# A change to a kernel

A Trainium2 kernel in Tile for eight cores. Each change is traced through the code before it is run; then its result is given, and at the end why.

## The inputs

From the reference program:

~~~python
kernel_name = 'mk_macaron_d2_jaxref_r8_ea7215'
~~~

The reference program's inputs, by name, type and shape, before any split over the cores:

~~~text
L0_attn_x: bfloat16 [8, 512, 128]
L0_attn_Wq: bfloat16 [128, 128]
L0_attn_Wk: bfloat16 [128, 128]
L0_attn_Wv: bfloat16 [128, 128]
L0_attn_Wo: bfloat16 [128, 128]
L0_attn_bo: bfloat16 [128]
L0_ffn_Wr: bfloat16 [128, 32]
L0_ffn_br: bfloat16 [32]
L0_ffn_Wg_s: bfloat16 [128, 64]
L0_ffn_bg_s: bfloat16 [64]
L0_ffn_Wu_s: bfloat16 [128, 64]
L0_ffn_bu_s: bfloat16 [64]
L0_ffn_Wd_s: bfloat16 [64, 128]
L0_ffn_bd_s: bfloat16 [128]
L0_ffn_Wg: bfloat16 [32, 128, 64]
L0_ffn_bg: bfloat16 [32, 64]
L0_ffn_Wu: bfloat16 [32, 128, 64]
L0_ffn_bu: bfloat16 [32, 64]
L0_ffn_Wd: bfloat16 [32, 64, 128]
L0_ffn_bd: bfloat16 [32, 128]
L1_attn_w_qkv: bfloat16 [128, 384]
L1_attn_w_out: bfloat16 [128, 128]
L1_attn_b_out: bfloat16 [128]
L1_attn_gamma: bfloat16 [128]
L1_attn_beta: bfloat16 [128]
L1_ffn_W1: bfloat16 [8, 128, 512]
L1_ffn_b1: bfloat16 [8, 512]
L1_ffn_W2: bfloat16 [8, 512, 128]
L1_ffn_b2: bfloat16 [8, 128]
L1_ffn_Wr: bfloat16 [128, 8]
L1_ffn_br: bfloat16 [8]
~~~

## The kernel

This version passes the check below.

~~~python
from contextlib import nullcontext
import concourse.bass as bass
from concourse import mybir
F32 = mybir.dt.float32
BF = mybir.dt.bfloat16
I32 = mybir.dt.int32
ACT = mybir.ActivationFunctionType
ALU = mybir.AluOpType
AX = mybir.AxisListType
NT = 4
T = 512
TH = 256
STAGES = 6
RS8 = 0.35355339059327373
SMAX = 64.0
LAG = 3
SPEC = 8
def input_shard_spec():
    return {"L0_attn_x": (("core_a", "core_b", "hbm"), None, None)}
def kernel(tc, ins, outs):
    nc = tc.nc
    out = outs[0]
    row = lambda ap: ap.rearrange("(o e) -> o e", o=1)
    with (
        tc.sbuf_pool(name="const", bufs=1) as cp,
        tc.sbuf_pool(name="work", bufs=2) as wp,
        tc.psum_pool(name="pbig", bufs=3) as pbig,
        tc.psum_pool(name="pacc", bufs=1) as pacc,
        tc.psum_pool(name="pmisc", bufs=1) as pmisc,
        tc.tile_pool(name="dram", bufs=2, space=bass.MemoryType.DRAM) as dp,
    ):
        xb = cp.tile([128, NT, 128], BF, name="xb")
        xsrc = ins["L0_attn_x"][0].rearrange("(t p) d -> p t d", p=128)
        nc.sync.dma_start(out=xb[:, 0:2, :], in_=xsrc[:, 0:2, :])
        nc.scalar.dma_start(out=xb[:, 2:4, :], in_=xsrc[:, 2:4, :])
        junk = cp.tile([1, 1], F32, name="junk")
        junk0 = cp.tile([1, 1], F32, name="junk0")
        nc.vector.memset(junk0[:], 0.0)
        nc.scalar.activation(out=junk[:], in_=junk0[:], func=ACT.Silu)
        wr = cp.tile([128, 32], BF, name="wr")
        br = cp.tile([1, 32], BF, name="br")
        wg = cp.tile([128, 33, 64], BF, name="wg")
        wu = cp.tile([128, 33, 64], BF, name="wu")
        wd = cp.tile([128, 17, 128], BF, name="wd")
        bd = cp.tile([33, 128], BF, name="bd")
        def ld0(q):
            nc.sync.dma_start(out=wg[:, 8 * q:8 * q + 8, :], in_=ins["L0_ffn_Wg"][8 * q:8 * q + 8].rearrange("e h i -> h e i"))
            nc.scalar.dma_start(out=wu[:, 8 * q:8 * q + 8, :], in_=ins["L0_ffn_Wu"][8 * q:8 * q + 8].rearrange("e h i -> h e i"))
        def ld0d(q):
            nc.sync.dma_start(out=wd[:, 4 * q:4 * q + 4, :], in_=ins["L0_ffn_Wd"][8 * q:8 * q + 8].rearrange("(p e) i d -> (e i) p d", e=2))
        nc.sync.dma_start(out=wr[:], in_=ins["L0_ffn_Wr"][:, :])
        nc.scalar.dma_start(out=br[:], in_=row(ins["L0_ffn_br"][:]))
        wgp = cp.tile([128, 33, 64], BF, name="wgp")
        wup = cp.tile([128, 33, 64], BF, name="wup")
        ld0(0)
        for i, (w, nme) in enumerate(((wgp, "bg"), (wup, "bu"))):
            (nc.sync, nc.scalar)[i].dma_start(out=w[127:128, 0:32, :], in_=ins["L0_ffn_" + nme].rearrange("(o e) i -> o e i", o=1))
            nc.sync.dma_start(out=w[127:128, 32, :], in_=row(ins["L0_ffn_" + nme + "_s"][:]))
        ld0(1)
        ld0d(0)
        ld0(2)
        ld0(3)
        ld0d(1)
        nc.sync.dma_start(out=bd[0:32, :], in_=ins["L0_ffn_bd"][:, :])
        nc.sync.dma_start(out=bd[32:33, :], in_=row(ins["L0_ffn_bd_s"][:]))
        nc.sync.dma_start(out=wg[:, 32, :], in_=ins["L0_ffn_Wg_s"][:, :])
        nc.sync.dma_start(out=wu[:, 32, :], in_=ins["L0_ffn_Wu_s"][:, :])
        ld0d(2)
        ld0d(3)
        nc.sync.dma_start(out=wd[0:64, 16, :], in_=ins["L0_ffn_Wd_s"][:, :])
        wqk_raw = cp.tile([128, 4, 128], BF, name="wqk_raw")
        for i, nme in enumerate(["Wq", "Wk", "Wv", "Wo"]):
            nc.sync.dma_start(out=wqk_raw[:, i, :], in_=ins["L0_attn_" + nme][:, :])
        wv0, wo0 = wqk_raw[:, 2, :], wqk_raw[:, 3, :]
        bo0 = cp.tile([1, 128], BF, name="bo0")
        nc.sync.dma_start(out=bo0[:], in_=row(ins["L0_attn_bo"][:]))
        w1 = cp.tile([128, 8, 512], BF, name="w1")
        w1r = cp.tile([128, 8, 512], BF, name="w1r")
        w1p = w1
        w2 = cp.tile([128, 8, 4, 128], BF, name="w2")
        wr1 = cp.tile([128, 8], BF, name="wr1")
        wr1r = cp.tile([128, 8], BF, name="wr1r")
        wr1p = cp.tile([128, 8], BF, name="wr1p")
        b2 = cp.tile([8, 128], BF, name="b2")
        wqkv1 = cp.tile([128, 384], BF, name="wqkv1")
        qkv4 = wqkv1.rearrange("p (g j c d) -> p g j c d", g=4, j=4, c=3)
        wv1 = cp.tile([128, 16, 8], BF, name="wv1")
        wo1 = cp.tile([128, 128], BF, name="wo1")
        bo1 = cp.tile([1, 128], BF, name="bo1")
        gam = cp.tile([128, 128], BF, name="gam")
        bet = cp.tile([128, 128], BF, name="bet")
        identf = cp.tile([128, 128], F32, name="identf")
        mk = cp.tile([128, 16, 8], BF, name="mk")
        zz = cp.tile([128, 128], BF, name="zz")
        wqp = cp.tile([128, 2, 4, 4, 32], BF, name="wqp")
        wqp1 = cp.tile([128, 2, 4, 4, 32], BF, name="wqp1")
        qkc = cp.tile([128, 3], F32, name="qkc")
        ti = cp.tile([128, 3, 4, 8], F32, name="ti")
        pts = [cp.tile([128, 4, 2, 16, 32], BF, name="pts%d" % i) for i in range(3)]
        sel8 = cp.tile([8, 8, 128], BF, name="sel8")
        ident = cp.tile([128, 128], BF, name="ident")
        lmat = cp.tile([128, 128], BF, name="lmat")
        e127 = cp.tile([1, 128], BF, name="e127")
        ones = cp.tile([128, 128], BF, name="ones")
        zer = cp.tile([1, 128], BF, name="zer")
        mhalf = cp.tile([128, 2, 1], F32, name="mhalf")
        nc.vector.memset(ones[:], 1.0)
        nc.gpsimd.affine_select(out=ident[:], in_=ones[:], pattern=[[-1, 128]], base=0, channel_multiplier=1,
                                compare_op=ALU.is_equal, fill=0.0)
        nc.gpsimd.affine_select(out=lmat[:], in_=ident[:], pattern=[[0, 128]], base=127, channel_multiplier=-1,
                                compare_op=ALU.is_gt, fill=-1.0)
        nc.vector.memset(lmat[:, 127:128], 0.0)
        nc.vector.memset(e127[:], 0.0)
        nc.vector.memset(e127[:, 127:128], 1.0)
        nc.vector.memset(mhalf[:], -0.5)
        nc.vector.memset(zer[:], 0.0)
        x = [cp.tile([128, 2, 128], F32, name="x%d" % h) for h in range(2)]
        xnf = [cp.tile([128, 2, 128], BF, name="xnf%d" % h) for h in range(2)]
        for h in range(2):
            nc.vector.memset(xnf[h][:, :, 127:128], 1.0)
        def w_tile(shape, dt, name, h, bufs=1):
            return wp.tile(shape, dt, tag="%s_%d" % (name, h), name="%s_%d" % (name, h), bufs=bufs)
        pows = []
        wbs = []
        def stats(src, h):
            st = w_tile([128, 2, 6], F32, "st", h)
            mv = w_tile([128, 2, 2], F32, "mv", h)
            rs = w_tile([128, 2, 1], F32, "rs", h)
            for t in range(2):
                nc.vector.bn_stats(out=st[:, t, :], in_=src[:, t, :])
            for t in range(2):
                nc.vector.bn_aggr(out=mv[:, t, :], in_=st[:, t, :])
            nc.vector.tensor_scalar(out=rs[:], in0=mv[:, :, 1:2], scalar1=1e-5, scalar2=None, op0=ALU.add)
            pows.append(nc.gpsimd.tensor_tensor(out=rs[:], in0=rs[:], in1=mhalf[:], op=ALU.pow))
            return mv, rs
        def ln(src, w, h, perm=False):
            mv, rs = stats(src, h)
            xn = w_tile([128, 2, 128], BF, "xn", h) if w == 128 else xnf[h]
            tp = pmisc.tile([128, 2, 128], BF, tag="misc", name="tp")
            xT = w_tile([128, TH], BF, "xT", h)
            for t in range(2):
                nc.vector.tensor_scalar(out=xn[:, t, 0:w], in0=src[:, t, 0:w], scalar1=mv[:, t, 0:1], scalar2=rs[:, t, 0:1],
                                        op0=ALU.subtract, op1=ALU.mult)
                nc.tensor.transpose(tp[:, t, :], xn[:, t, :], ident[:])
            nc.scalar.copy(out=xT[:], in_=tp[:].rearrange("p t d -> p (t d)"))
            if not perm:
                return xn, xT
            xq = w_tile([128, TH], BF, "xq", h)
            nc.vector.tensor_copy(out=xq[:].rearrange("p (b a r) -> p b a r", b=4, a=4),
                                  in_=tp[:].rearrange("p t d -> p (t d)").rearrange("p (r a b) -> p b a r", a=4, b=4))
            return xn, xT, xq
        def zero_acc(ps, r):
            nc.tensor.matmul(ps, lhsT=zer[:], rhs=r, start=True, stop=False, skip_group_check=True)
        def mm(o, l, r):
            nc.tensor.matmul(o, lhsT=l, rhs=r, start=False, stop=False, skip_group_check=True)
        wrp = cp.tile([128, 2, 32], BF, name="wrp")
        def prep0(q):
            n = 8 if q < 4 else 1
            s = slice(8 * q, 8 * q + n)
            ps = pbig.tile([128, 2, 8, 64], F32, tag="big", name="pw")
            for i, w in enumerate((wg, wu)):
                nc.tensor.matmul(ps[:, i, 0:n].rearrange("p e i -> p (e i)"), lhsT=lmat[:], rhs=w[:, s, :].rearrange("p e i -> p (e i)"), start=True, stop=True)
            nc.scalar.copy(out=wgp[0:127, s, :], in_=ps[0:127, 0, 0:n])
            nc.scalar.copy(out=wup[0:127, s, :], in_=ps[0:127, 1, 0:n])
        def prepr():
            ps = pmisc.tile([128, 32], F32, tag="misc", name="pr")
            nc.tensor.matmul(ps[:], lhsT=lmat[:], rhs=wr[:], start=True, stop=False)
            nc.tensor.matmul(ps[:], lhsT=e127[:], rhs=br[:], start=False, stop=True)
            nc.vector.tensor_copy(out=wrp[:, 0, :], in_=ps[:])
            nc.vector.tensor_tensor(out=wrp[:, 1, :], in0=ps[:], in1=wrp[:, 0, :], op=ALU.subtract)
        def router0(xTs, h):
            n = len(xTs)
            tag = h if n == 1 else 2
            lg = pmisc.tile([128, 2 * n, 32], F32, tag="misc", name="lg")
            for t in range(2 * n):
                for i in range(2):
                    nc.tensor.matmul(lg[:, t, :], lhsT=xTs[t // 2][:, t % 2 * 128:(t % 2 + 1) * 128], rhs=wrp[:, i, :], start=i == 0, stop=i == 1)
            lgs = w_tile([128, 2 * n, 32], F32, "lgs", tag)
            aff = w_tile([128, 2 * n, 32], F32, "aff", tag)
            msk = w_tile([128, 2 * n, 32], F32, "msk", tag)
            m8 = w_tile([128, 2 * n, 8], F32, "m8", tag)
            ww = w_tile([128, 2 * n, 33], BF, "ww", tag)
            sm = w_tile([128, 2 * n, 1], F32, "sm", tag)
            nc.scalar.activation(out=aff[:], in_=lg[:], func=ACT.Tanh, scale=0.5)
            nc.vector.tensor_copy(out=lgs[:], in_=lg[:])
            for t in range(2 * n):
                nc.vector.max(out=m8[:, t, :], in_=lgs[:, t, :])
            nc.vector.tensor_tensor(out=msk[:], in0=lgs[:], in1=m8[:, :, 7:8].to_broadcast([128, 2 * n, 32]), op=ALU.is_ge)
            nc.vector.scalar_tensor_tensor(out=aff[:], in0=aff[:], scalar=1.0, in1=msk[:], op0=ALU.add, op1=ALU.mult)
            nc.vector.reduce_sum(out=sm[:], in_=aff[:], axis=AX.X)
            nc.vector.tensor_scalar(out=sm[:], in0=sm[:], scalar1=2e-9, scalar2=None, op0=ALU.add)
            nc.vector.reciprocal(out=sm[:], in_=sm[:])
            nc.vector.memset(ww[:, :, 32:33], 0.5)
            nc.vector.scalar_tensor_tensor(out=ww[:, :, 0:32], in0=aff[:], scalar=0.5, in1=sm[:].to_broadcast([128, 2 * n, 32]),
                                           op0=ALU.mult, op1=ALU.mult)
            wtp = pmisc.tile([33, 2 * n, 128], BF, tag="misc", name="wtp")
            for t in range(2 * n):
                nc.tensor.transpose(wtp[:, t, :], ww[:, t, :], ident[:])
            res = []
            for i in range(n):
                wT = w_tile([33, TH], BF, "wT", h + i)
                nc.vector.tensor_copy(out=wT[:], in_=wtp[:, 2 * i:2 * i + 2].rearrange("p t d -> p (t d)"))
                wsc = dp.tile([32, TH], BF, tag="wsc%d" % (h + i), name="wsc")
                nc.sync.dma_start(out=wsc[:], in_=wT[0:32, :])
                wb = w_tile([128, 16, TH], BF, "wb", h + i)
                for q in range(2):
                    for e in range(2):
                        wbs.append(nc.sync.dma_start(out=wb[64 * e:64 * e + 64, 8 * q:8 * q + 8, :],
                                                     in_=wsc[:].rearrange("(p e) (o t) -> e o p t", e=2, o=1)[e, :, 8 * q:8 * q + 8, :].to_broadcast([64, 8, TH])))
                res.append((xTs[i], wT, wb))
            return res
        def ffn0_pre(src, h):
            return router0([ln(src, 127, h)[1]], h)[0]
        def ffn0_main(src, h, pre, last, pe_after=None, act_after=None):
            xT, wT, wb = pre
            acc = pacc.tile([128, 2, 128], F32, tag="acc", name="acc")
            hs = [None] * 9
            def up(q):
                P, n = (128, 2) if q < 8 else (64, 1)
                gu = pbig.tile([128, 2, 2, TH], F32, tag="big", name="gu")
                with (tc.issue_after(pe_after) if pe_after is not None else nullcontext()):
                    for i, w in enumerate((wgp, wup)):
                        for j in range(n):
                            l = w[:, 4 * q + 2 * j:4 * q + 2 * j + 2, :].rearrange("p a b -> p (a b)") if q < 8 else w[:, 32, :]
                            nc.tensor.matmul(gu[0:P, i, j, :], lhsT=l, rhs=xT[:], start=True, stop=True)
                s = wp.tile([128, 2, TH], BF, tag="s", name="s", bufs=3)
                hh = wp.tile([128, 2, TH], BF, tag="h", name="h", bufs=9)
                with (tc.issue_after(act_after) if act_after is not None else nullcontext()):
                    nc.scalar.activation(out=s[0:P, 0:n], in_=gu[0:P, 0, 0:n], func=ACT.Silu)
                nc.vector.tensor_tensor(out=hh[0:P, 0:n], in0=gu[0:P, 1, 0:n], in1=s[0:P, 0:n], op=ALU.mult)
                hs[q] = hh
                last["s"] = s
            def down(q):
                P, n = (128, 2) if q < 8 else (64, 1)
                hh = hs[q]
                h2 = wp.tile([128, 2, TH], BF, tag="h2", name="h2", bufs=3)
                if q < 8:
                    eng = nc.vector if q % 3 == 1 else nc.gpsimd
                    r = eng.tensor_tensor(out=h2[:], in0=wb[:, 2 * q:2 * q + 2, :], in1=hh[:], op=ALU.mult)
                    if eng is nc.gpsimd:
                        last["pool"] = r
                else:
                    nc.vector.tensor_scalar(out=h2[0:P, 0], in0=hh[0:P, 0], scalar1=0.5, scalar2=None, op0=ALU.mult)
                for j in range(n):
                    for t in range(2):
                        mm(acc[:, t, :], h2[0:P, j, t * 128:(t + 1) * 128], wd[0:P, 2 * q + j, :])
            order = [0, 1, 2, 3, 4, 5, 6, 8, 7]
            for i in range(9 + LAG):
                if i < 9:
                    up(order[i])
                if i == LAG - 1:
                    zero_acc(acc[:].rearrange("p t d -> p (t d)"), xT[0:1, :])
                    for t in range(2):
                        mm(acc[:, t, :], wT[:, t * 128:(t + 1) * 128], bd[:])
                if i >= LAG:
                    down(order[i - LAG])
                yield
            nc.vector.tensor_tensor(out=x[h][:], in0=acc[:], in1=src, op=ALU.add)
        def vtok(V, xT, wv, h):
            ps = pmisc.tile([128, 2, 128], F32, tag="misc", name="vps")
            for t in range(2):
                nc.tensor.matmul(ps[:, t, :], lhsT=xT[:, t * 128:(t + 1) * 128], rhs=wv, start=True, stop=True)
            nc.vector.tensor_copy(out=V[:, 2 * h:2 * h + 2, :, 0:8], in_=ps[:].rearrange("p t (h d) -> p t h d", h=16))
        def proj(oT, wo, bo):
            ps = pmisc.tile([128, 2, 128], F32, tag="misc", name="ops")
            for t in range(2):
                nc.tensor.matmul(ps[:, t, :], lhsT=oT[:, t * 128:(t + 1) * 128], rhs=wo, start=True, stop=False)
                nc.tensor.matmul(ps[:, t, :], lhsT=ones[0:1, :], rhs=bo[:], start=False, stop=True)
            return ps
        qT0 = cp.tile([128, 4, T], BF, name="qT0")
        kT0 = cp.tile([128, 4, T], BF, name="kT0")
        qv = qT0[:].rearrange("p g (x r) -> p g x r", r=32)
        V0 = cp.tile([128, NT, 16, 9], BF, name="V0")
        V1 = cp.tile([128, NT, 16, 9], BF, name="V1")
        sq = cp.tile([128, 2, 2, 128], F32, name="sq")
        n2 = cp.tile([128, 2, NT, 16], F32, name="n2")
        def attn0_pre(h):
            xn, xT, xq = ln(x[h], 128, h, perm=True)
            yield
            for gp in range(2):
                if gp:
                    yield
                ps = pbig.tile([128, 2, 2, TH], F32, tag="big", name="qk")
                for i, rhs in enumerate((xq, xT)):
                    for j in range(2):
                        nc.tensor.matmul(ps[:, i, j, :], lhsT=wqp[:, i, 2 * gp + j].rearrange("p a b -> p (a b)"), rhs=rhs[:], start=True, stop=True)
                hi = wp.tile([128, 2, 2, TH], BF, tag="hi", name="hi", bufs=2)
                nc.scalar.activation(out=hi[:], in_=ps[:], func=ACT.Identity, bias=qkc[:, 0:1])
                nc.vector.scalar_tensor_tensor(out=qv[:, 2 * gp:2 * gp + 2, :, 16 * h:16 * h + 16], in0=hi[:, 0].rearrange("p j (x r) -> p j x r", r=16),
                                               scalar=qkc[:, 1:2], in1=ps[:, 0].rearrange("p j (x r) -> p j x r", r=16), op0=ALU.mult, op1=ALU.add)
                nc.vector.scalar_tensor_tensor(out=kT0[:, 2 * gp:2 * gp + 2, TH * h:TH * h + TH], in0=hi[:, 1], scalar=qkc[:, 2:3], in1=ps[:, 1],
                                               op0=ALU.mult, op1=ALU.add)
            yield
            vtok(V0, xT, wv0, h)
            qk = pmisc.tile([128, 2, 2, 128], F32, tag="misc", name="qkt")
            for i in range(2):
                for t in range(2):
                    nc.tensor.matmul(qk[:, i, t, :], lhsT=xT[:, t * 128:(t + 1) * 128], rhs=wqk_raw[:, i, :], start=True, stop=True)
            nc.scalar.activation(out=sq[:], in_=qk[:], func=ACT.Square)
            nc.vector.reduce_sum(out=n2[:, :, 2 * h:2 * h + 2, :], in_=sq[:].rearrange("p i t (h d) -> p i t h d", d=8), axis=AX.X)
        def attn0_flag():
            n3 = cp.tile([128, 2, 16], F32, name="n3")
            n4 = cp.tile([16, 2], F32, name="n4")
            n5 = cp.tile([16, 1], BF, name="n5")
            fli = cp.tile([1, 1], I32, name="fli")
            nc.vector.reduce_max(out=n3[:], in_=n2[:].rearrange("p i t h -> p i h t"), axis=AX.X)
            ntp = pmisc.tile([16, 2, 128], F32, tag="misc", name="ntp")
            for i in range(2):
                nc.tensor.transpose(ntp[:, i, :], n3[:, i, :], identf[:])
            nc.vector.reduce_max(out=n4[:], in_=ntp[:], axis=AX.X)
            nc.vector.tensor_tensor(out=n4[:, 0:1], in0=n4[:, 0:1], in1=n4[:, 1:2], op=ALU.mult)
            nc.vector.tensor_scalar(out=n5[:], in0=n4[:, 0:1], scalar1=8.0 * SMAX * SMAX, scalar2=None, op0=ALU.is_le)
            fl = pmisc.tile([1, 1], F32, tag="misc", name="fl")
            nc.tensor.matmul(fl[:], lhsT=n5[:], rhs=ones[0:16, 0:1], start=True, stop=True)
            nc.vector.tensor_copy(out=fli[:], in_=fl[:])
            return nc.values_load(fli[0:1, 0:1], min_val=0, max_val=16)
        units = [(hp, k) for hp in range(8) for k in range(4)]
        exps = []
        def score0(i):
            hp, k = units[i]
            pt = pts[hp % 3]
            sc = pbig.tile([128, 2, 16, 32], F32, tag="big", name="st")
            for u in range(2):
                h = 2 * hp + u
                g, j = h // 4, h % 4
                m = nc.tensor.matmul(sc[:, u, :, 8 * k:32], lhsT=kT0[32 * j:32 * j + 25, g, k * 128:(k + 1) * 128],
                                     rhs=qv[32 * j:32 * j + 25, g, :, 8 * k:32], start=True, stop=True, tile_position=(32 * j, 0))
            a = nc.scalar.activation(out=pt[:, k, :, :, 8 * k:32], in_=sc[:, :, :, 8 * k:32], func=ACT.Exp, scale=RS8)
            dg = pt[:, k, :, :, 8 * k:8 * k + 8]
            nc.gpsimd.affine_select(out=dg, in_=dg, pattern=[[0, 2], [1, 4], [4, 4], [16, 8]], base=0,
                                    channel_multiplier=-1, compare_op=ALU.is_ge, fill=0.0)
            return m, a
        def softmax_fallback(safe):
            with tc.If(safe != 16):
                qn = cp.tile([128, NT, 128], BF, name="qn")
                kg = cp.tile([128, T], BF, name="kg")
                mp = cp.tile([128, NT, 4, 32], BF, name="mp")
                nc.vector.memset(mp[:], 0.0)
                with tc.For_i(0, 4, 1) as g:
                    qg = qT0[:, bass.ds(g, 1), :].rearrange("p o (x t r) -> p (o t) x r", t=4, r=8)
                    nc.vector.tensor_copy(out=qn[:].rearrange("p t (x r) -> p t x r", r=8), in_=qg)
                    nc.vector.tensor_copy(out=kg[:], in_=kT0[:, bass.ds(g, 1), :].rearrange("p o t -> p (o t)"))
                    for t in range(NT):
                        n = (t + 1) * 128
                        for jp in range(2):
                            sc = pbig.tile([128, 2, T], F32, tag="big", name="sc")
                            for u in range(2):
                                j = 2 * jp + u
                                nc.tensor.matmul(sc[:, u, 0:n], lhsT=qn[32 * j:32 * j + 24, t, :],
                                                 rhs=kg[32 * j:32 * j + 24, 0:n], start=True, stop=False, tile_position=(32 * j, 0))
                                nc.tensor.matmul(sc[:, u, n - 128:n], lhsT=mk[:].rearrange("p x r -> p (x r)"), rhs=ident[:], start=False, stop=True)
                            nc.vector.tensor_reduce(out=mp[:, t, 2 * jp:2 * jp + 2, 24:25], in_=sc[:, :, 0:n], axis=AX.X, op=ALU.max, negate=True)
                    mt = pmisc.tile([128, NT, 128], BF, tag="misc", name="mt")
                    for t in range(NT):
                        nc.tensor.transpose(mt[:, t, :], mp[:, t].rearrange("p a b -> p (a b)"), ident[:])
                    nc.vector.tensor_tensor(out=qg, in0=mt[:].rearrange("p t (x r) -> p t x r", r=8), in1=qg, op=ALU.add)
                for i in range(SPEC):
                    score0(i)
        accs0 = [None, None]
        def pv0(i):
            hp, k = units[i]
            pt = pts[hp % 3]
            f = hp // 4
            if i % 16 == 0:
                accs0[f] = pacc.tile([128, 4, 8, 9], F32, tag="acc", name="pv0")
                zero_acc(accs0[f][:].rearrange("p a b c -> p (a b c)"), pt[0:1, 0].rearrange("p u x r -> p (u x r)")[:, 0:288])
            for u in range(2):
                for b in range(4):
                    mm(accs0[f][:, b, 2 * (hp % 4) + u, :], pt[:, k, u, 4 * b:4 * b + 4, :].rearrange("p a r -> p (a r)"), V0[:, k, 2 * hp + u, :])
        def attn0_tail(f):
            o = w_tile([128, 8, 4, 8], BF, "o", f)
            rc = w_tile([128, 4, 8, 1], F32, "rc", f)
            nc.vector.reciprocal(out=rc[:], in_=accs0[f][:, :, :, 8:9])
            nc.vector.tensor_tensor(out=o[:].rearrange("p h b d -> p b h d"), in0=accs0[f][:, :, :, 0:8],
                                    in1=rc[:].to_broadcast([128, 4, 8, 8]), op=ALU.mult)
            oT = w_tile([128, TH], BF, "oT", f)
            nc.vector.transpose(out=oT[:], in_=o[:].rearrange("p h b d -> p (h b d)"))
            ps = proj(oT, wo0, bo0)
            nc.vector.tensor_tensor(out=x[f][:], in0=ps[:], in1=x[f][:], op=ALU.add)
        def ffn1_pre(h):
            xn, xT = ln(x[h], 127, h)
            lg = pmisc.tile([128, 2, 8], F32, tag="misc", name="lg1")
            for t in range(2):
                nc.tensor.matmul(lg[:, t, :], lhsT=xT[:, t * 128:(t + 1) * 128], rhs=wr1p[:], start=True, stop=True)
            ls = w_tile([128, 2, 8], F32, "ls", h)
            m8 = w_tile([128, 2, 8], F32, "m81", h)
            mk8 = w_tile([128, 2, 8], F32, "mk8", h)
            mn8 = w_tile([128, 2, 8], F32, "mn8", h)
            mx = w_tile([128, 2, 1], F32, "mx", h)
            sm = w_tile([128, 2, 1], F32, "sm1", h)
            rr = w_tile([128, 2, 8], BF, "rr", h)
            nc.vector.tensor_copy(out=ls[:], in_=lg[:])
            for t in range(2):
                nc.vector.max(out=m8[:, t, :], in_=ls[:, t, :])
            nc.vector.tensor_tensor(out=mk8[:], in0=ls[:], in1=m8[:, :, 1:2].to_broadcast([128, 2, 8]), op=ALU.is_ge)
            nc.vector.tensor_tensor(out=mk8[:], in0=mk8[:], in1=ls[:], op=ALU.mult)
            nc.vector.reduce_max(out=mx[:], in_=mk8[:], axis=AX.X)
            nc.vector.tensor_tensor(out=mk8[:], in0=mk8[:], in1=mx[:].to_broadcast([128, 2, 8]), op=ALU.subtract)
            nc.scalar.activation(out=mk8[:], in_=mk8[:], func=ACT.Tanh, scale=0.5)
            nc.vector.tensor_scalar(out=mn8[:], in0=mk8[:], scalar1=-1.0, scalar2=1.0, op0=ALU.mult, op1=ALU.add)
            nc.vector.reciprocal(out=mn8[:], in_=mn8[:])
            nc.vector.scalar_tensor_tensor(out=mk8[:], in0=mk8[:], scalar=1.0, in1=mn8[:], op0=ALU.add, op1=ALU.mult)
            nc.vector.reduce_sum(out=sm[:], in_=mk8[:], axis=AX.X)
            nc.vector.reciprocal(out=sm[:], in_=sm[:])
            nc.vector.scalar_tensor_tensor(out=rr[:], in0=mk8[:], scalar=0.5, in1=sm[:].to_broadcast([128, 2, 8]), op0=ALU.mult, op1=ALU.mult)
            rtp = pmisc.tile([8, 2, 128], BF, tag="misc", name="rtp")
            for t in range(2):
                nc.tensor.transpose(rtp[:, t, :], rr[:, t, :], ident[:])
            rT = w_tile([8, TH], BF, "rT", h)
            nc.vector.tensor_copy(out=rT[:], in_=rtp[:].rearrange("p t d -> p (t d)"))
            xss = []
            for ep in range(4):
                rb = pmisc.tile([128, 2, TH], F32, tag="misc", name="rb")
                for u in range(2):
                    nc.tensor.matmul(rb[:, u, :], lhsT=sel8[:, 2 * ep + u, :], rhs=rT[:], start=True, stop=True)
                xs = w_tile([128, 2, TH], BF, "xs", h, bufs=4)
                nc.vector.tensor_tensor(out=xs[:], in0=rb[:], in1=xT[:].rearrange("p (o t) -> p o t", o=1).to_broadcast([128, 2, TH]), op=ALU.mult)
                xss.append(xs)
            return xT, rT, xss
        def ffn1_main(h, pre):
            xT, rT, xss = pre
            acc = pacc.tile([128, 2, 128], F32, tag="acc", name="acc1")
            hh = [None] * 8
            def up(e):
                ph = pbig.tile([128, 4, TH], F32, tag="big", name="ph")
                hh[e] = wp.tile([128, 4, TH], BF, tag="hs", name="hs", bufs=4)
                for c in range(4):
                    nc.tensor.matmul(ph[:, c, :], lhsT=w1p[:, e, c * 128:(c + 1) * 128], rhs=xss[e // 2][:, e % 2, :], start=True, stop=True)
                nc.scalar.activation(out=hh[e][:], in_=ph[:], func=ACT.Relu)
            def down(e):
                for c in range(4):
                    for t in range(2):
                        mm(acc[:, t, :], hh[e][:, c, t * 128:(t + 1) * 128], w2[:, e, c, :])
            for e in range(9):
                if e < 8:
                    up(e)
                if e == 0:
                    zero_acc(acc[:].rearrange("p t d -> p (t d)"), xT[0:1, :])
                    for t in range(2):
                        mm(acc[:, t, :], rT[:, t * 128:(t + 1) * 128], b2[:])
                if e >= 1:
                    down(e - 1)
                yield
            nc.vector.tensor_tensor(out=x[h][:], in0=acc[:], in1=x[h][:], op=ALU.add)
        qT1 = cp.tile([128, 4, T], BF, name="qT1")
        kT1 = cp.tile([128, 4, T], BF, name="kT1")
        xns = [None, None]
        def attn1_pre(h):
            xn, xT = ln(x[h], 128, h)
            xns[h] = xn
            yield
            for gp in range(2):
                if gp:
                    yield
                ps = pbig.tile([128, 2, 2, TH], F32, tag="big", name="qk1")
                for i in range(2):
                    for j in range(2):
                        nc.tensor.matmul(ps[:, i, j, :], lhsT=wqp1[:, i, 2 * gp + j].rearrange("p a b -> p (a b)"), rhs=xT[:], start=True, stop=True)
                nc.scalar.activation(out=qT1[:, 2 * gp:2 * gp + 2, TH * h:TH * h + TH], in_=ps[:, 0], func=ACT.Copy, scale=RS8)
                nc.vector.tensor_copy(out=kT1[:, 2 * gp:2 * gp + 2, TH * h:TH * h + TH], in_=ps[:, 1])
            yield
            vtok(V1, xT, wv1[:].rearrange("p h d -> p (h d)"), h)
        accs1 = [None, None]
        pt1 = {}
        def score1(u):
            hq, kp, hp = u
            sc = pbig.tile([128, 2, 2, TH], F32, tag="big", name="st1")
            pt1[u] = wp.tile([128, 2, 2, TH], BF, tag="pt", name="pt1", bufs=6)
            for kk in range(2):
                k = 2 * kp + kk
                for w in range(2):
                    g, j = hp // 2, 2 * (hp % 2) + w
                    nc.tensor.matmul(sc[:, w, kk, :], lhsT=kT1[32 * j:32 * j + 8, g, k * 128:(k + 1) * 128],
                                     rhs=qT1[32 * j:32 * j + 8, g, TH * hq:TH * hq + TH], start=True, stop=True, tile_position=(32 * j, 0))
            if hp % 3 == 1:
                for w in range(2):
                    nc.vector.tensor_scalar(out=pt1[u][:, w], in0=sc[:, w], scalar1=0.0, scalar2=None, op0=ALU.max)
            else:
                nc.scalar.activation(out=pt1[u][:], in_=sc[:], func=ACT.Relu)
        def pv1(u):
            hq, kp, hp = u
            if (kp, hp) == (0, 0):
                accs1[hq] = pacc.tile([128, 2, 16, 9], F32, tag="acc", name="pv1")
                zero_acc(accs1[hq][:].rearrange("p a b c -> p (a b c)"), pt1[u][0:1].rearrange("p a b c -> p (a b c)")[:, 0:288])
            for w in range(2):
                for kk in range(2):
                    for t in range(2):
                        mm(accs1[hq][:, t, 2 * hp + w, :], pt1[u][:, w, kk, t * 128:(t + 1) * 128], V1[:, 2 * kp + kk, 2 * hp + w, :])
        def attn1_main(hq):
            us = [(hq, kp, hp) for kp in range(2) for hp in range(8)]
            L = 2
            for i in range(16 + L):
                if i < 16:
                    score1(us[i])
                if i >= L:
                    pv1(us[i - L])
                yield
        def attn1_tail(h, xn):
            acc = accs1[h]
            o = w_tile([128, 2, 16, 8], BF, "o1", h)
            rc = w_tile([128, 2, 16, 1], F32, "rc1", h)
            nc.vector.tensor_scalar(out=rc[:], in0=acc[:, :, :, 8:9], scalar1=1e-6, scalar2=None, op0=ALU.add)
            nc.vector.reciprocal(out=rc[:], in_=rc[:])
            nc.vector.tensor_tensor(out=o[:], in0=acc[:, :, :, 0:8], in1=rc[:].to_broadcast([128, 2, 16, 8]), op=ALU.mult)
            tp = pmisc.tile([128, 2, 128], BF, tag="misc", name="tp2")
            for t in range(2):
                nc.tensor.transpose(tp[:, t, :], o[:, t].rearrange("p h d -> p (h d)"), ident[:])
            oT = w_tile([128, TH], BF, "oT", h)
            nc.scalar.copy(out=oT[:], in_=tp[:].rearrange("p t d -> p (t d)"))
            ps = proj(oT, wo1[:], bo1)
            y = w_tile([128, 2, 128], F32, "y", h)
            nc.vector.tensor_tensor(out=y[:], in0=ps[:], in1=xn[:], op=ALU.add)
            xb2 = w_tile([128, 2, 128], F32, "xb2", h)
            for t in range(2):
                nc.gpsimd.tensor_tensor(out=xb2[:, t, :], in0=x[h][:, t, :], in1=bet[:], op=ALU.add)
            mv, rs = stats(y, h)
            yb = w_tile([128, 2, 128], BF, "yb", h)
            yc = w_tile([128, 2, 128], BF, "yc", h)
            for t in range(2):
                nc.vector.tensor_scalar(out=yb[:, t, :], in0=y[:, t, :], scalar1=mv[:, t, 0:1], scalar2=rs[:, t, 0:1],
                                        op0=ALU.subtract, op1=ALU.mult)
            nc.vector.tensor_tensor(out=yc[:], in0=yb[:], in1=gam[:].rearrange("p (o d) -> p o d", o=1).to_broadcast([128, 2, 128]), op=ALU.mult)
            nc.vector.tensor_tensor(out=x[h][:], in0=xb2[:], in1=yc[:], op=ALU.add)
        def run(main, bg=None, start=0):
            for i, _ in enumerate(main):
                if bg is not None and i >= start:
                    next(bg, None)
            if bg is not None:
                for _ in bg:
                    pass
        def preps():
            for q in range(1, 4):
                prep0(q)
                yield
                if q == 3:
                    prep0(4)
                yield
        prepr()
        xTs = [ln(xb[:, 2 * h:2 * h + 2, :], 127, h)[1] for h in range(2)]
        prep0(0)
        pre = router0(xTs, 0)
        with tc.issue_after(pows[1].ins):
            for i in range(3):
                for k in range(1, 4):
                    nc.gpsimd.memset(pts[i][:, k, :, :, 0:8 * k], 0.0)
            nc.gpsimd.memset(wqp[:], 0.0)
            nc.gpsimd.tensor_copy(out=identf[:], in_=ident[:])
            nc.gpsimd.memset(zz[:], 0.0)
            nc.gpsimd.affine_select(out=mk[:].rearrange("p x r -> p (x r)"), in_=zz[:], pattern=[[1, 4], [4, 4], [16, 8]], base=0,
                                    channel_multiplier=-1, compare_op=ALU.is_ge, fill=-1.0e6)
            for i, r in enumerate((24, 16, 8)):
                nc.gpsimd.memset(ti[:, i], 1.0 if i == 0 else -1.0)
                nc.gpsimd.affine_select(out=ti[:, i], in_=ti[:, i], pattern=[[-32, 4], [-1, 8]], base=-r, channel_multiplier=1,
                                        compare_op=ALU.is_equal, fill=0.0)
            nc.gpsimd.memset(ti[:, 0, :, 1:8], 0.0)
            nc.gpsimd.memset(V0[:, :, :, 8:9], 1.0)
            nc.gpsimd.memset(V1[:, :, :, 8:9], 1.0)
            nc.gpsimd.memset(sel8[:], 1.0)
            nc.gpsimd.affine_select(out=sel8[:], in_=sel8[:], pattern=[[-1, 8], [0, 128]], base=0,
                                    channel_multiplier=1, compare_op=ALU.is_equal, fill=0.0)
            nc.gpsimd.memset(wqp1[:], 0.0)
            for i in range(2):
                for c in range(3):
                    nc.gpsimd.tensor_copy(out=wqp[:, i, :, :, 8 * c:8 * c + 8], in_=wqk_raw[:, i, :].rearrange("p (g j d) -> p g j d", g=4, j=4))
        nc.vector.reduce_sum(out=qkc[:], in_=ti[:].rearrange("p i j d -> p i (j d)"), axis=AX.X)
        nc.vector.tensor_tensor(out=qkc[:, 2:3], in0=qkc[:, 2:3], in1=qkc[:, 0:1], op=ALU.add)
        last = {}
        run(ffn0_main(xb[:, 0:2, :], 0, pre[0], last), preps(), 0)
        with tc.issue_after(wbs[-1].ins):
            for q in range(4):
                s = slice(2 * q, 2 * q + 2)
                nc.sync.dma_start(out=w1[0:127, s, :], in_=ins["L1_ffn_W1"][s, 0:127, :].rearrange("e d h -> d e h"))
                nc.sync.dma_start(out=w1r[:, s, :], in_=ins["L1_ffn_W1"][s, 127:128, :].rearrange("e o h -> o e h").to_broadcast([128, 2, 512]))
            for e in range(8):
                nc.sync.dma_start(out=w2[:, e], in_=ins["L1_ffn_W2"][e].rearrange("(c p) d -> p c d", p=128))
            nc.sync.dma_start(out=w1p[127:128], in_=ins["L1_ffn_b1"].rearrange("(o e) h -> o e h", o=1))
            nc.sync.dma_start(out=wr1[:], in_=ins["L1_ffn_Wr"][:, :])
            nc.sync.dma_start(out=wr1r[:], in_=ins["L1_ffn_Wr"][127:128, :].to_broadcast([128, 8]))
            nc.sync.dma_start(out=wr1p[127:128], in_=row(ins["L1_ffn_br"][:]))
            nc.sync.dma_start(out=b2[:], in_=ins["L1_ffn_b2"][:, :])
            nc.sync.dma_start(out=wqkv1[:], in_=ins["L1_attn_w_qkv"][:, :])
            nc.sync.dma_start(out=wo1[:], in_=ins["L1_attn_w_out"][:, :])
            nc.sync.dma_start(out=bo1[:], in_=row(ins["L1_attn_b_out"][:]))
            nc.sync.dma_start(out=gam[:], in_=row(ins["L1_attn_gamma"][:]).to_broadcast([128, 128]))
            nc.sync.dma_start(out=bet[:], in_=row(ins["L1_attn_beta"][:]).to_broadcast([128, 128]))
        if STAGES >= 2:
            run(ffn0_main(xb[:, 2:4, :], 1, pre[1], last), attn0_pre(0), 5)
        else:
            run(ffn0_main(xb[:, 2:4, :], 1, pre[1], last))
        if STAGES >= 2:
            nc.scalar.activation(out=junk[:], in_=last["s"][0:1, 0, 0:1], func=ACT.Exp)
            run(attn0_pre(1))
            for i in range(SPEC):
                score0(i)
            safe = attn0_flag()
            softmax_fallback(safe)
            for e in range(8):
                nc.vector.tensor_tensor(out=w1p[0:127, e], in0=w1[0:127, e], in1=w1r[0:127, e], op=ALU.subtract)
            nc.vector.tensor_tensor(out=wr1p[0:127], in0=wr1[0:127], in1=wr1r[0:127], op=ALU.subtract)
            for i in range(2):
                nc.vector.tensor_copy(out=wqp1[:, i, :, :, 0:8], in_=qkv4[:, :, :, i, :])
            nc.vector.tensor_copy(out=wv1[:], in_=wqkv1.rearrange("p (h c d) -> p h c d", h=16, c=3)[:, :, 2, :])
            L = 4
            done = 0
            for i in range(SPEC, 32 + L):
                if i < 32:
                    m, a = score0(i)
                for _ in range(2):
                    if done <= i - L:
                        pv0(done)
                        done += 1
                        if done in (16, 32):
                            f = done // 16 - 1
                            attn0_tail(f)
                            if STAGES >= 3:
                                pre[f] = ffn0_pre(x[f][:], f)
        if STAGES >= 3:
            pe_a, act_a = m.ins, a.ins
            with tc.issue_after(act_a):
                nc.scalar.activation(out=junk[:], in_=junk0[:], func=ACT.Silu)
            run(ffn0_main(x[0][:], 0, pre[0], last, pe_a, act_a))
            if STAGES >= 4:
                pre1 = [ffn1_pre(0), None]
            run(ffn0_main(x[1][:], 1, pre[1], last, pe_a, act_a))
        if STAGES >= 4:
            pre1[1] = ffn1_pre(1)
            run(ffn1_main(0, pre1[0]))
            if STAGES >= 5:
                run(ffn1_main(1, pre1[1]), attn1_pre(0), 3)
                run(attn1_main(0), attn1_pre(1), 4)
                attn1_tail(0, xns[0])
                if STAGES >= 6:
                    pre1[0] = ffn1_pre(0)
                run(attn1_main(1))
                attn1_tail(1, xns[1])
                if STAGES >= 6:
                    pre1[1] = ffn1_pre(1)
            else:
                run(ffn1_main(1, pre1[1]))
        for h in range(2):
            if STAGES >= 6:
                run(ffn1_main(h, pre1[h]))
            mine = cp.tile([128, TH], BF, name="mine%d" % h)
            evh = cp.tile([128, 8, TH], BF, name="every%d" % h)
            nc.vector.tensor_copy(out=mine[:], in_=x[h][:].rearrange("p t d -> p (t d)"))
            with tc.collective(replica_groups=[list(range(8))], shared_outs=[evh[:]], sems=1) as cc:
                (recv,) = cc.sems
                cc.remote_dma_broadcast_einops(evh[:], mine[:], remote_sem=recv, repeat="R p f -> S p R f")
                cc.wait_inc(recv, 16, acquire=[evh[:]])
            for t in range(2):
                (nc.sync, nc.scalar)[t].dma_start(out=out[:, TH * h + 128 * t:TH * h + 128 * t + 128, :].rearrange("r p d -> p r d"),
                                                  in_=evh[:, :, 128 * t:128 * t + 128])
~~~

## The check

Each version is built for the chip and then run in the instruction-level simulator with its race detector on. The run must end, and the outputs must be finite and agree with the reference within bounds. A version can fail by a data race, a semaphore race, a deadlock, NaN or inf, wrong values, a read of memory that it has not written, or a refusal by the build. The simulator fills memory that was never written with NaN and refuses most reads of bytes that still belong to an earlier tile. Tile gives a tile its slot at its first write; tiles of one tag take their slots in the order in which the code first writes them, while other ready work may be reordered; a deadlock over slots is found when the kernel is built. The race detector takes semaphore waits and drains, with what follows from them, as order. Queue order serves between TensorE's matmuls and transposes, except in the row-tile case below; on another engine it does not order a compute instruction's write after an earlier compute instruction's read, whatever the distance. It also counts as data races, when nothing orders them, two engines on one PSUM bank and 32-partition quadrant, reads included; two matmuls from different row tiles of one tiling mode into one bank and quadrant; and two Pool instructions in which different Q7 cores both read or both write the same 16 partitions, the cores being counted from each operand's start partition. A wait on an engine's compute instruction covers its earlier compute instructions. Most reads of SBUF or PSUM bytes last written under another tensor's name are refused, padding included.

## Change 1, to the kernel above

~~~diff
--- before.py
+++ after.py
@@ -107,7 +107,7 @@
         nc.vector.memset(ones[:], 1.0)
         nc.gpsimd.affine_select(out=ident[:], in_=ones[:], pattern=[[-1, 128]], base=0, channel_multiplier=1,
                                 compare_op=ALU.is_equal, fill=0.0)
-        nc.gpsimd.affine_select(out=lmat[:], in_=ident[:], pattern=[[0, 128]], base=127, channel_multiplier=-1,
+        lsel = nc.gpsimd.affine_select(out=lmat[:], in_=ident[:], pattern=[[0, 128]], base=127, channel_multiplier=-1,
                                 compare_op=ALU.is_gt, fill=-1.0)
         nc.vector.memset(lmat[:, 127:128], 0.0)
         nc.vector.memset(e127[:], 0.0)
@@ -122,6 +122,7 @@
             return wp.tile(shape, dt, tag="%s_%d" % (name, h), name="%s_%d" % (name, h), bufs=bufs)
         pows = []
         wbs = []
+        tps = []
         def stats(src, h):
             st = w_tile([128, 2, 6], F32, "st", h)
             mv = w_tile([128, 2, 2], F32, "mv", h)
@@ -141,7 +142,7 @@
             for t in range(2):
                 nc.vector.tensor_scalar(out=xn[:, t, 0:w], in0=src[:, t, 0:w], scalar1=mv[:, t, 0:1], scalar2=rs[:, t, 0:1],
                                         op0=ALU.subtract, op1=ALU.mult)
-                nc.tensor.transpose(tp[:, t, :], xn[:, t, :], ident[:])
+                tps.append(nc.tensor.transpose(tp[:, t, :], xn[:, t, :], ident[:]))
             nc.scalar.copy(out=xT[:], in_=tp[:].rearrange("p t d -> p (t d)"))
             if not perm:
                 return xn, xT
@@ -224,7 +225,7 @@
                             l = w[:, 4 * q + 2 * j:4 * q + 2 * j + 2, :].rearrange("p a b -> p (a b)") if q < 8 else w[:, 32, :]
                             nc.tensor.matmul(gu[0:P, i, j, :], lhsT=l, rhs=xT[:], start=True, stop=True)
                 s = wp.tile([128, 2, TH], BF, tag="s", name="s", bufs=3)
-                hh = wp.tile([128, 2, TH], BF, tag="h", name="h", bufs=9)
+                hh = wp.tile([128, 2, TH], BF, tag="h", name="h", bufs=12)
                 with (tc.issue_after(act_after) if act_after is not None else nullcontext()):
                     nc.scalar.activation(out=s[0:P, 0:n], in_=gu[0:P, 0, 0:n], func=ACT.Silu)
                 nc.vector.tensor_tensor(out=hh[0:P, 0:n], in0=gu[0:P, 1, 0:n], in1=s[0:P, 0:n], op=ALU.mult)
@@ -535,33 +536,26 @@
                 if q == 3:
                     prep0(4)
                 yield
-        prepr()
-        xTs = [ln(xb[:, 2 * h:2 * h + 2, :], 127, h)[1] for h in range(2)]
-        prep0(0)
+        with tc.issue_after(lsel.ins):
+            xTs = [ln(xb[:, 2 * h:2 * h + 2, :], 127, h)[1] for h in range(2)]
+        with tc.issue_after(tps[-1].ins):
+            prepr()
+            prep0(0)
         pre = router0(xTs, 0)
         with tc.issue_after(pows[1].ins):
-            for i in range(3):
-                for k in range(1, 4):
-                    nc.gpsimd.memset(pts[i][:, k, :, :, 0:8 * k], 0.0)
-            nc.gpsimd.memset(wqp[:], 0.0)
-            nc.gpsimd.tensor_copy(out=identf[:], in_=ident[:])
-            nc.gpsimd.memset(zz[:], 0.0)
-            nc.gpsimd.affine_select(out=mk[:].rearrange("p x r -> p (x r)"), in_=zz[:], pattern=[[1, 4], [4, 4], [16, 8]], base=0,
-                                    channel_multiplier=-1, compare_op=ALU.is_ge, fill=-1.0e6)
             for i, r in enumerate((24, 16, 8)):
                 nc.gpsimd.memset(ti[:, i], 1.0 if i == 0 else -1.0)
                 nc.gpsimd.affine_select(out=ti[:, i], in_=ti[:, i], pattern=[[-32, 4], [-1, 8]], base=-r, channel_multiplier=1,
                                         compare_op=ALU.is_equal, fill=0.0)
             nc.gpsimd.memset(ti[:, 0, :, 1:8], 0.0)
-            nc.gpsimd.memset(V0[:, :, :, 8:9], 1.0)
-            nc.gpsimd.memset(V1[:, :, :, 8:9], 1.0)
-            nc.gpsimd.memset(sel8[:], 1.0)
-            nc.gpsimd.affine_select(out=sel8[:], in_=sel8[:], pattern=[[-1, 8], [0, 128]], base=0,
-                                    channel_multiplier=1, compare_op=ALU.is_equal, fill=0.0)
-            nc.gpsimd.memset(wqp1[:], 0.0)
+            for i in range(3):
+                for k in range(1, 4):
+                    nc.gpsimd.memset(pts[i][:, k, :, :, 0:8 * k], 0.0)
+            nc.gpsimd.memset(wqp[:], 0.0)
             for i in range(2):
                 for c in range(3):
                     nc.gpsimd.tensor_copy(out=wqp[:, i, :, :, 8 * c:8 * c + 8], in_=wqk_raw[:, i, :].rearrange("p (g j d) -> p g j d", g=4, j=4))
+            nc.gpsimd.memset(V0[:, :, :, 8:9], 1.0)
         nc.vector.reduce_sum(out=qkc[:], in_=ti[:].rearrange("p i j d -> p i (j d)"), axis=AX.X)
         nc.vector.tensor_tensor(out=qkc[:, 2:3], in0=qkc[:, 2:3], in1=qkc[:, 0:1], op=ALU.add)
         last = {}
@@ -584,9 +578,19 @@
             nc.sync.dma_start(out=gam[:], in_=row(ins["L1_attn_gamma"][:]).to_broadcast([128, 128]))
             nc.sync.dma_start(out=bet[:], in_=row(ins["L1_attn_beta"][:]).to_broadcast([128, 128]))
         if STAGES >= 2:
-            run(ffn0_main(xb[:, 2:4, :], 1, pre[1], last), attn0_pre(0), 5)
+            run(ffn0_main(xb[:, 2:4, :], 1, pre[1], last), attn0_pre(0), 8)
         else:
             run(ffn0_main(xb[:, 2:4, :], 1, pre[1], last))
+        with tc.issue_after(last["pool"].ins):
+            nc.gpsimd.tensor_copy(out=identf[:], in_=ident[:])
+            nc.gpsimd.memset(zz[:], 0.0)
+            nc.gpsimd.affine_select(out=mk[:].rearrange("p x r -> p (x r)"), in_=zz[:], pattern=[[1, 4], [4, 4], [16, 8]], base=0,
+                                    channel_multiplier=-1, compare_op=ALU.is_ge, fill=-1.0e6)
+            nc.gpsimd.memset(V1[:, :, :, 8:9], 1.0)
+            nc.gpsimd.memset(sel8[:], 1.0)
+            nc.gpsimd.affine_select(out=sel8[:], in_=sel8[:], pattern=[[-1, 8], [0, 128]], base=0,
+                                    channel_multiplier=1, compare_op=ALU.is_equal, fill=0.0)
+            nc.gpsimd.memset(wqp1[:], 0.0)
         if STAGES >= 2:
             nc.scalar.activation(out=junk[:], in_=last["s"][0:1, 0, 0:1], func=ACT.Exp)
             run(attn0_pre(1))
@@ -626,8 +630,8 @@
             pre1[1] = ffn1_pre(1)
             run(ffn1_main(0, pre1[0]))
             if STAGES >= 5:
-                run(ffn1_main(1, pre1[1]), attn1_pre(0), 3)
-                run(attn1_main(0), attn1_pre(1), 4)
+                run(ffn1_main(1, pre1[1]), attn1_pre(0), 7)
+                run(attn1_main(0), attn1_pre(1), 5)
                 attn1_tail(0, xns[0])
                 if STAGES >= 6:
                     pre1[0] = ffn1_pre(0)
~~~

### Trace

1. The diff, in order.
 - `lsel` names the Pool `affine_select` that writes `lmat`.
 - `tps = []` is a new Python list, and `ln` appends each transpose to it.
 - Tag `h` goes from 9 to 12 slots of [128,2,256] BF.
 - At the start, `ln` for both halves now comes before `prepr`/`prep0(0)`. The lns are under `issue_after(lsel.ins)`, the preps under `issue_after(tps[-1].ins)`.
 - The Pool setup block is reordered: `ti`, `pts`, `wqp` and its copies, then the V0 ones column.
 - `identf`, `zz`, `mk`, the V1 ones column, `sel8` and the `wqp1` memset move after the second `ffn0_main`, under `issue_after(last["pool"].ins)`.
 - Background starts change: 5 to 8 for `attn0_pre(0)`, 3 to 7 for `attn1_pre(0)`, 4 to 5 for `attn1_pre(1)`.

2. Space for tag `h`. One tile is 2·256·2 = 1024 B, so growth is 3072 B per partition. Does the total still fit? Sum of `cp`, with small tiles padded to 32 B:
 - `xb` to `br` 1216; `wg`, `wu` 8448; `wd` 4352; `bd` 256; `wgp`, `wup` 8448; `wqk_raw` 1024; `bo0` 256. Running total 24000.
 - `w1`, `w1r`, `w2` 24576; `wr1` family 96; `b2` 256; `wqkv1` 768; `wv1`, `wo1`, `bo1`, `gam`, `bet` 1280; `identf` 512; `mk`, `zz` 512. Total 52000.
 - `wqp`, `wqp1` 4096; `qkc` 32; `ti` 384; `pts` 24576; `sel8` 2048; five 256 B constants 1280; `mhalf` 32. Total 84448.
 - `x` 2048; `xnf` 1024; `wrp` 128; `qT0`, `kT0` 8192; V0, V1 2304; `sq` 2048; `n2` 512; `n3`–`fli` 224; `qn`, `kg`, `mp` 3072; `qT1`, `kT1` 8192; `mine` 1024; `every` 8192. Total 121408.

 Sum of `wp`:
 - stats 256; `xn`, `xT`, `xq` 3072; router tiles 4032; `wT` 1024; `wb` 16384; `s` 3072; `h` 12288; `h2` 3072; `hi` 4096. Total 47296.
 - `o`, `rc`, `oT` 2304; ffn1 small tiles 704; `rT` 1024; `xs` 8192; `hs` 8192; `pt` 12288; `o1`, `rc1` 1280; `y`, `xb2` 4096; `yb`, `yc` 2048. Total 87424.

 Together 208832 B. The Trainium skill's SBUF page gives 224 KiB less 16 KiB of descriptor scratch, about 208 KiB = 212992 B. About 4160 B remain. It fits, though any builder-held constants would come out of that margin.

3. Does the new start order break the one-slot `misc` tag? First writes now run tp(h=0), tp(h=1), pr, lg. `pr` needs tp(h=1) released, which needs `nc.scalar.copy(out=xT[:]...)` of h=1, and that depends on `xb`, `ident` and the pow. None of these needs `wrp`, `wgp` or `lmat`'s product. `lg` then needs `wrp`, read out of `pr` by two vector instructions, and both `xT`s. The chain runs one way, and the NoSync edges from the prep matmuls to the last transpose agree with it.

4. Is `tps[-1]` the intended instruction, and can the edges make a cycle? Two calls of `ln` append 2+2 transposes, so the last is h=1, t=1. It needs `ident`, `xn` and the pow; the pow follows `lsel`, which needs only `ident`. `prepr` needs `lmat` after the vector memset of column 127. No edge leads back from a transpose to a prep. `pows[1]` is still the h=1 pow, since the list is filled in the same order. The `.ins` attribute is already taken from a Pool op, a matmul and an activation; for `transpose` and `affine_select` the return value is not printed.

5. The front Pool block. `ti` is written before `reduce_sum(out=qkc...)`. The `wqp` memset still precedes the six copies. `pts` zeros and V0 ones are traced before the first `score0` and `pv0`. Could the Q7 cores disagree on partitions? Every operand starts at partition 0, so core k handles the same 16 partitions in the memset and in the copy after it. Moving the V0 memset behind copies that wait for `wqk_raw` is only a delay: those loads depend on no Pool result.

6. The deferred block: does `last["pool"]` exist and mean the second run? `down` sets it when `q % 3 != 1` and q < 8. Order ends 6, 8, 7: q=6 is Pool, q=8 is the vector branch, q=7 has 7 % 3 = 1. So it is q=6 of the second `ffn0_main`, which has been driven to its end by then. That multiply needs `wb` and `hh`, neither of which needs anything deferred.

7. Every reader of a moved buffer against its new writer:
 - `identf` is first read in `attn0_flag`, traced after the block.
 - `mk` is read only in `softmax_fallback`, also later; `zz` is read only by `mk`'s select.
 - The V1 ones column is needed by `pv1`; `vtok(V1, ...)` writes columns 0:8 only.
 - `sel8` is read in `ffn1_pre`.
 - `wqp1` memset precedes `tensor_copy(out=wqp1[...0:8]...)`, which comes after the fallback.

 In code order all writes come first, so Tile derives the waits for each cross-engine read.

8. `attn0_pre(0)` from trip 8. Main has 12 trips, 0 to 11. The four steps land on 8 (ln), 9 (gp 0), 10 (gp 1), 11 (V0, norms). Last `up` is at trip 8, so the `big` tag goes gu×9 then qk×2 over three slots. A gu slot is freed by Silu and the multiply into `hh`, an `hh` slot by its read in `down`, and none of these needs a qk tile, so a deadlock here is unlikely. `acc` stays with main; `misc` is used by the background alone. `x[0]` was written by the first run.

9. `attn1_pre(0)` from trip 7. `ffn1_main` has trips 0 to 8: ln at 7, gp 0 at 8, the rest drained by `for _ in bg`. `attn1_main(0)` starts only after `run` returns, so `qT1`, `kT1` and V1 for half 0 are all traced first.

10. `attn1_pre(1)` from trip 5: is `kT1` of half 1 written before it is read? ln runs after trip 5, gp 0 after 6, gp 1 after 7, V1 after 8. `score1(us[8])` = (0,1,0) runs at trip 8, reading key tiles k=2,3 with g=0, written by gp 0 after trip 6. `us[12]` at trip 12 reads g=2, written by gp 1 after trip 7. `pv1(us[8])` runs at trip 10 and reads V1 tiles 2 and 3, traced after trip 8. Trips 0 to 7 have kp=0 and read k=0,1 from half 0. The margin at trip 8 is one full trip beyond gp 0, so no unwritten key is read. Slots: `big` alternates st1 and qk1, each freed by its own readers; the `acc` tile made at trip 2 is not touched by the background.

11. Weighing. No race, cycle or early read was found. The riskiest new access is `score1(us[8])` on half 1's keys, closed by `run(attn1_main(0), attn1_pre(1), 5)` placing gp 0 after trip 6. The remaining doubt is the roughly 4 KiB SBUF margin, and then the returned handles. The forecast is that this version will pass.

Verdict before the run: it passes the check (chance of passing: 88 in 100).

### Result

The version passed the check.

## Why change 1 passed

A near version read memory that it had not written, or went out of bounds:

~~~text
concourse.bass_interp.WorkerFailure: Worker process crashed during simulation: 1 (exit code 1), 2 (exit code 1), 3 (exit code 1), 4 (exit code 1), 5 (exit code 1), 6 (exit code 1), 7 (exit code 1), 8 (exit code 1)
Worker 1 raised RuntimeError: Attempt to read data for sbuf tensor kT1_210 (id: 61) accessed memory that's uninitialized
(The other workers' errors are in this exception's `raised`, and on stderr.)
~~~

From that version to this one:

~~~diff
--- before.py
+++ after.py
@@ -632,5 +632,5 @@
             if STAGES >= 5:
                 run(ffn1_main(1, pre1[1]), attn1_pre(0), 7)
-                run(attn1_main(0), attn1_pre(1), 7)
+                run(attn1_main(0), attn1_pre(1), 5)
                 attn1_tail(0, xns[0])
                 if STAGES >= 6:
~~~

The place most easily broken is `run(attn1_main(0), attn1_pre(1), 5)`. The first half's scores need the second half's keys, because `us` runs over `kp` 0 and 1 and `score1` reads `kT1[32 * j:32 * j + 8, g, k * 128:(k + 1) * 128]` with `k = 2 * kp + kk`. `us[8]` = (0,1,0) therefore reads columns 256 to 511 at trip 8.

`run` calls `next(bg, None)` after a trip's body, and `attn1_pre` takes four steps: ln, gp 0, gp 1, then V1. With start 5 they follow trips 5, 6, 7 and 8. Groups 0 and 1 of the half-1 keys are thus traced before trip 8, and V1 tiles 2 and 3 before `pv1(us[8])` at trip 10. Start 4 did the same one trip earlier.

With start 7, gp 0 follows trip 8, after `score1(us[8])` was traced. Tile can only make a read wait for a write that comes before it in the code, so the read meets bytes never written. The message names `kT1_210` as uninitialized, and the start number is the only line that differs. It names no instruction; by the code, `score1(us[8])` is the only read of `kT1` that comes before its write, since gp 0 and gp 1 follow trips 8 and 9. V1 would also have come too late there, after the body of trip 10, but that was not reached. The deciding order comes from the code, the refusal from the message.

On a chip. No chip run of this version is shown, and a pass in the simulator leaves that open.

The trace in hindsight. The forecast was right. Step 10 decided it: it placed gp 0 after trip 6, the half-1 key read at trip 8 and the V1 read at trip 10. Step 11 named the key read as the riskiest access.

The byte sum recounts to 121408 + 87424 = 208832, leaving about 4,000 below about 212,800.

The pass settles the two open doubts: the SBUF total with 12 slots of tag `h` is accepted, and the handles from `transpose` and `affine_select` carry `.ins`. Their return values were not printed, so step 4 rested on a guess there.

To carry over. When the start trip of an interleaved background generator moves later, list the trip after which each of its steps is traced and the first trip of the main loop that reads its output; the write must come first in code order.
